# A change to a kernel

A Trainium2 kernel in raw Bass. Each change is traced through the code before it is run; then its result is given, and at the end why.

## The inputs

From the reference program:

~~~python
kernel_name = 'mk_vit_tower_d4_tok_img768_r4_b3973d'
~~~

The reference program's inputs, by name, type and shape:

~~~text
x: float32 [16, 3, 96, 96]
L0_tok_W: float32 [192, 768]
L0_tok_b: float32 [192]
L0_tok_pos: float32 [1, 36, 192]
L0_attn_W_attn: float32 [192, 576]
L0_attn_b_attn: float32 [576]
L0_attn_W_proj: float32 [192, 192]
L0_attn_b_proj: float32 [192]
L0_ffn_router_w: float32 [192, 8]
L0_ffn_router_b: float32 [8]
L0_ffn_w1: float32 [8, 192, 512]
L0_ffn_w2: float32 [8, 192, 512]
L0_ffn_w3: float32 [8, 512, 192]
L1_attn_qkv_w: float32 [576, 192]
L1_attn_proj_w: float32 [192, 192]
L1_attn_proj_b: float32 [192]
L1_ffn_qkv_w: float32 [192, 2304]
L1_ffn_qkv_b: float32 [2304]
L1_ffn_q_norm_w: float32 [64]
L1_ffn_q_norm_b: float32 [64]
L1_ffn_k_norm_w: float32 [64]
L1_ffn_k_norm_b: float32 [64]
L1_ffn_wg_w: float32 [192, 10]
L1_ffn_wg0_w: float32 [192, 2]
L1_ffn_wg1_w: float32 [192, 2]
L1_ffn_proj_w: float32 [768, 192]
L1_ffn_proj_b: float32 [192]
L2_attn_gamma: float32 [192]
L2_attn_beta: float32 [192]
L2_attn_w_qkv: float32 [192, 2304]
L2_attn_w_out: float32 [768, 192]
L2_attn_b_out: float32 [192]
L2_ffn_w_router: float32 [8, 192]
L2_ffn_expert_bias: float32 [8]
L2_ffn_Wg: float32 [8, 384, 192]
L2_ffn_Wu: float32 [8, 384, 192]
L2_ffn_Wd: float32 [8, 192, 384]
L2_ffn_sg: float32 [384, 192]
L2_ffn_su: float32 [384, 192]
L2_ffn_sd: float32 [192, 384]
L3_attn_Wq: float32 [192, 192]
L3_attn_bq: float32 [192]
L3_attn_Wk: float32 [192, 192]
L3_attn_bk: float32 [192]
L3_attn_Wv: float32 [192, 192]
L3_attn_bv: float32 [192]
L3_attn_Wo: float32 [192, 192]
L3_attn_bo: float32 [192]
L3_ffn_router_w: float32 [16, 192]
L3_ffn_w1: float32 [192, 3072]
L3_ffn_w2: float32 [3072, 192]
~~~

## The kernel

This version passes the check below. Parts that the changes do not touch are left out, as marked.

~~~python
from contextlib import ExitStack
import numpy as np
import concourse.bass as bass
from concourse import mybir
ALU = mybir.AluOpType
ACT = mybir.ActivationFunctionType
F32 = mybir.dt.float32
BF16 = mybir.dt.bfloat16
X = mybir.AxisListType.X
B, N, C = 16, 36, 192
NC_ = 2
CR = (128, C - 128)
CB = (CR[0], CR[1] + 1)
TP = 96
NG = B * N // TP
TAU = 3
HB = 8
HN = HB * N
NB = N // TAU
TOKF = 768 // 128
# ... lines 21 to 23 left out
class Attn:
    def __init__(self, name, heads_of_group, dim, slot, stride, token_major, rope=False, qk_norm=False,
# ... lines 26 to 32 left out
        self.mask, self.gated, self.double_ln = mask, gated, double_ln
# ... lines 34 to 37 left out
        self.units = 2 * self.ng
        self.paired = dim == 16 and not token_major
        self.lag = 1 if token_major else 0
        self.first_out = max(self.ng + self.lag + 4, self.units + 1 if token_major else 0)
    def unit(self, u):
        return u % self.ng, u // self.ng
class Moe:
# ... lines 45 to 51 stand in the diff
    def unit(self, u):
        return u // self.per, u // self.chunks % 2, u % self.chunks
    def expert(self, u):
        s, _, ch = self.unit(u)
        return self.owner[s * self.chunks + ch]
    def weighted(self, u):
        return self.expert(u) < self.experts
    def at(self, i):
        n = i - (self.units - 2 * self.per)
        if n < 0:
            return i
        half, slot, ch = n // (2 * self.chunks), n // self.chunks % 2, n % self.chunks
        return self.units - 2 * self.per + slot * self.per + half * self.chunks + ch
    def place(self, u):
        return next(i for i in range(self.units) if self.at(i) == u)
    def half_end(self, j):
        return self.units - (1 - j) * 2 * self.chunks
    def run(self, i):
        return sum(self.starts_run(v) for v in range(i + 1)) - 1
    def starts_run(self, i):
        u, before = self.at(i), self.at(i - 1) if i else 0
        return i == 0 or (self.expert(u), self.unit(u)[1]) != (self.expert(before), self.unit(before)[1])
A0 = Attn("l0a", 3, 16, 32, N, True, rope=True, mask="causal")
A1 = Attn("l1f", 2, 64, 64, N, True, qk_norm=True, gated=True)
A2 = Attn("l2a", 2, 64, 64, N, False, double_ln=True)
# ... lines 77 to 83 stand in the diff
A0.then, A1.then, A2.then, A3.then = M0, None, M2, M3
UNIT0 = {a.name: sum(x.units for x in ATTNS[:i]) for i, a in enumerate(ATTNS)}
TM0 = {A0.name: 0, A1.name: A0.units}
V0 = {a.name: sum(2 * x.vpieces for x in ATTNS[:i]) for i, a in enumerate(ATTNS)}
MU0 = {m.name: sum(x.units for x in MOES[:i]) for i, m in enumerate(MOES)}
MS0 = {m.name: sum(x.slots for x in MOES[:i]) for i, m in enumerate(MOES)}
SG0 = {M0.name: 0, M2.name: M0.units}
AM0 = {m.name: sum(x.weighted(u) for x in MOES[:i] for u in range(x.units)) for i, m in enumerate(MOES)}
SLOTS = [(m, s) for m in MOES for s in range(m.slots)]
RING = 2
PARTS = 9
WG_ = 1024
GRP = 14
STAGES = [("attn", A0), ("moe", M0), ("grid", None), ("attn", A1), ("attn", A2), ("moe", M2), ("attn", A3), ("moe", M3)]
XT0_N = [2 * sum(1 for k, a in STAGES[:i] if k != "attn" or a.tm) for i in range(len(STAGES))]
# ... lines 99 to 104 stand in the diff
def pieces(a, i):
    n = 4 if a.tm else 3
    return range(a.vpieces * (i - 1) // n, a.vpieces * i // n) if 1 <= i <= n else ()
def second_half(stage, a):
    return {A0: 3, A1: 4, A2: 6, A3: 3}[a]
# ... lines 110 to 117 left out
    return sum(SLOTS[i][0].per for i in range(n + 1))
# ... lines 119 to 123 left out
def bass_vit_tower(nc, t, out):
    with ExitStack() as ctx:
        def sb(name, shape, dt=F32):
            return ctx.enter_context(nc.sbuf_tensor(name, shape, dt))
        def sem(name):
            return ctx.enter_context(nc.semaphore(name))
        PS = ctx.enter_context(nc.psum_tensor("PS", [128, 8, 512], F32))
# ... lines 131 to 134 left out
        def Y(g):
            return PS[0:TP, (2, 2, 3, 0, 0, 1)[g], (g % TAU % 2) * C:(g % TAU % 2 + 1) * C]
        H = sb("H", [TP, NG, C])
        XN = sb("XN", [TP, NG, 256])
        XT = sb("XT", [128, NC_, B * N])
        ACC = sb("ACC", [128, NG, C])
        BIG = sb("BIG", [128, TOKF * B * N])
        OT = sb("OT", [128, 6 * B * N])
# ... lines 143 to 151 left out
        nhalf = sb("nhalf", [128, 16])
# ... lines 153 to 178 left out
        rl = sb("rl", [128, 4, 16 * 16])
# ... lines 180 to 182 left out
        maxp = sb("maxp", [TP, NG])
        top8 = sb("top8", [TP, NG, 8])
# ... lines 185 to 192 left out
        with ExitStack() as place:
            def sb1(name, shape, dt=F32):
                return place.enter_context(nc.sbuf_tensor(name, shape, dt))
            QB = [sb1(f"QB{r}", [128, HB, 128]) for r in range(2)]
            KS = [sb1(f"KS{r}", [128, HN]) for r in range(2)]
            VS = sb1("VS", [128, HB, 768])
            ES = [sb1(f"ES{r}", [128, HN]) for r in range(2)]
            PN = [sb1(f"PN{r}", [128, HB, VW]) for r in range(2)]
# ... lines 201 to 207 stand in the diff
            return af(m, m.at(m.half_end(j) - 1 - part))
        def weight(m, e, j):
            if m is M2:
                flat = wqkv["l1f"][:, :, :].rearrange("p c f -> p (c f)")
            elif e < 6:
                flat = BIG
# ... lines 214 to 227 left out
        S = {n: sem(n) for n in (
            "in_first", "in_const", "gu_in0", "gu_in1", "dn_in0", "dn_in1", "out_written", "h_out",
            "centred", "patch_summed", "pads",
            "ln_stats", "ln_rstd", "ln_normed", "ln_turned", "xt0_ready", "xt1_ready", "xv0_ready", "xv1_ready",
# ... lines 232 to 238 stand in the diff
            "comb_made", "ct_ready", "ct_sb", "cb_ready", "cb_sb0", "cb_sb1", "f_sb", "ysum_ready",
            "grid_ready", "grid_sb", "grid_product", "grid_s", "grid_e", "grid_o", "grid_turned", "grid_osb",
# ... lines 241 to 252 left out
        def xt_copy(copy, c, j, grid):
            k, cols = CR[c], slice(HN * j, HN * (j + 1))
# ... lines 255 to 263 left out
        def turned(j, c, lo, hi):
            return PS[lo:hi, 4 + 2 * j + c, 0:HN]
# ... lines 266 to 282 left out
        def _(sp):
            for k in range(TOKF):
                sp.dma_start(WTOK[:, k, :], t["wtok"][:, k, :]).then_inc(in_patch[k], 16)
                sp.dma_start(BIG[:, k * B * N:(k + 1) * B * N], t["patch"][:, k, :]).then_inc(in_patch[k], 16)
            def qkv(a):
                for c in range(NC_):
                    sp.dma_start(wqkv[a.name][0:CB[c], c, :], t[f"wqkv_{a.name}_{c}"]).then_inc(in_att[a.name], 16)
# ... lines 290 to 336 left out
            for j in range(2):
                sp.wait_ge(S["h_out"], j + 1)
                sp.dma_start(out.rearrange("b n f -> (b n) f").rearrange("(j p t) f -> j p (t f)", j=2, t=TAU)[j],
                             H[:, TAU * j:TAU * (j + 1), :].rearrange("p t f -> p (t f)")).then_inc(S["out_written"], 16)
            sp.wait_ge(S["out_written"], 32)
        @block.tensor
        def _(pe):
            mm, tr = nc.tensor.matmul, nc.tensor.transpose
            def turn(k, j):
                moe = STAGES[k][0] == "moe"
                for tau in range(TAU):
                    if tau == 0:
                        pe.wait_ge(S["ln_normed"], 2 * k + j + 1)
                    for c in range(NC_):
                        x = XN[:, TAU * j + tau, c * 128:c * 128 + CR[c]]
                        last = tr(PS[0:CR[c], 4 + 2 * j + c, tau * TP:(tau + 1) * TP], x, cst[0:TP, 0:TP])
                        if moe and c:
                            last = mm(PS[64:128, 5 + 2 * j, tau * TP:(tau + 1) * TP], x, cst[0:TP, 0:TP],
                                      start=True, stop=True)
                last.then_inc(S["ln_turned"], 1)
            def wait_xt(k, j):
                pe.wait_ge(S["xt0_ready"], XT0_N[k] + j + 1)
                pe.wait_ge(S["xt1_ready"], 2 * k + j + 1)
            def wait_xv(a, j):
                pe.wait_ge(S["xv0_ready"], 2 * XV_N[a.name] + j + 1)
# ... lines 362 to 370 stand in the diff
            def moe(m, stage):
                u0, mi = MU0[m.name], MOES.index(m)
                def hidden(u):
                    s, j, ch = m.unit(u)
                    U, r, cols = u0 + u, s % RING, slice(HN * j, HN * (j + 1))
                    if ch == 0 and j == 0:
                        pe.wait_ge(S["gu_lo"], 2 * (slot_index(m, s) + 1))
# ... lines 378 to 385 stand in the diff
                        o = PS[:, 2 * k + u % 2, 0:HN]
                        w = slice((k * m.chunks + ch) * 128, (k * m.chunks + ch + 1) * 128)
                        mm(o, WH[r][:, 0, w], XH[:, cols], start=True, stop=False)
                        mm(o, WH[r][:, 0, w], XL[:, cols], start=False, stop=False)
                        mm(o, WL[r][:, 0, w], XH[:, cols], start=False, stop=False)
                        mm(o, WH[r][:, 1, w], X1[:, cols], start=False, stop=False)
                        last = mm(o, WL[r][:, 1, w], X1[:, cols], start=False, stop=True)
# ... lines 393 to 400 left out
                def spread(e, j, bank):
                    mm(PS[:, bank, 0:HN], picks(m, e), CT[:, HN * j:HN * (j + 1)],
                       start=True, stop=True).then_inc(S["cb_ready"], 1)
                def spread_both(e):
                    if e == 0:
                        pe.wait_ge(S["ct_sb"], mi + 1)
                    for j in range(2):
                        if e >= 1:
                            pe.wait_ge(cb_sb[j], 8 * mi + e)
                        spread(e, j, 6 + j)
# ... lines 411 to 417 left out
                def down(i):
# ... lines 419 to 421 left out
                    pe.wait_ge(S["ah_lo"], I + 1)
# ... lines 423 to 433 left out
                    mm(FB(j, 0), W[:, 0:128], lo, start=False, stop=final)
                    mm(FB(j, 1), both, lo, start=False, stop=final).then_inc(S["w3_done"], 1)
                def by_tokens(j):
                    f1, f2 = summed(m, j, 0), summed(m, j, 1)
                    pe.wait_ge(S["f_sb"], 4 * mi + 2 * j + 2)
                    for tau in range(TAU):
                        bank, o = 4 + 2 * j + tau // 2, tau % 2 * C
                        rows = slice(tau * TP, (tau + 1) * TP)
# ... lines 442 to 457 stand in the diff
                        down(u - m.lag)
                    if u - m.lag == m.half_end(0) + 2:
                        by_tokens(0)
                if stage + 1 < len(STAGES):
                    turn(stage + 1, 0)
                by_tokens(1)
            def attention(a, stage):
                u0 = UNIT0[a.name]
                W, P2 = wqkv[a.name], wp[a.name]
                def gate_logits():
# ... lines 468 to 472 left out
                    last.then_inc(S["logits"], 1)
                def token_major(u):
# ... lines 475 to 480 left out
                    if g == 0:
                        wait_xt(stage, j)
# ... lines 483 to 489 left out
                def qk(u):
                    g, j = a.unit(u)
                    U = u0 + u
                    if a.tm:
                        pe.wait_ge(S["tm_done"], TM0[a.name] + u + 1)
                    if a.gated and u == 0:
                        pe.wait_ge(S["r_shift"], 2)
# ... lines 497 to 530 left out
                def scores(u):
                    U = u0 + u
# ... lines 533 to 547 left out
                def turn_probs(u):
                    U = u0 + u
# ... lines 550 to 556 left out
                def mix(u):
                    U = u0 + u
# ... lines 559 to 583 left out
                for i in range(a.units + lag + 4):
# ... lines 585 to 603 left out
                    if i == a.first_out:
                        pe.wait_ge(S["o_sb"], u0 + a.ng)
# ... lines 606 to 611 left out
                    if late == 2:
                        pe.wait_ge(S["o_sb"], u0 + a.units - 2)
# ... lines 614 to 616 left out
                pe.wait_ge(S["s_taken"], u0 + a.units)
                turn(stage + 1, 0)
                pe.wait_ge(S["o_sb"], u0 + a.units)
                output(range(TAU, NG), range(a.ng - 2, a.ng)).then_inc(S["y_ready"], 1)
            def grid_attention(stage):
                pe.wait_ge(in_att["grid"], 48)
                for i in range(NG):
# ... lines 624 to 626 left out
                    if ks == 0:
                        wait_xt(stage, j)
# ... lines 629 to 635 left out
                pe.wait_ge(S["grid_sb"], NG)
# ... lines 637 to 669 left out
        def _(act):
            activation = nc.scalar.activation
            def evac_xt(k, kind, a, j):
# ... lines 673 to 676 left out
                act.wait_ge(S["ln_turned"], 2 * k + j + 1)
                if kind != "attn" or a.tm:
                    xt_copy(copy, 0, j, kind == "grid").then_inc(S["xt0_ready"], 1)
                if kind == "attn":
                    copy(xv_half(0, j, 128).rearrange("k b (m t) -> k t b m", t=TAU),
                         PS[:, 4 + 2 * j, 0:HN].rearrange("k (t b m) -> k t b m", t=TAU, b=HB)).then_inc(S["xv0_ready"], 1)
            def evac_split(k, m, j):
                def copy(o, i):
                    return activation(o, i, ACT.Copy)
                mi, cols = MOES.index(m), slice(HN * j, HN * (j + 1))
                act.wait_ge(S["ln_turned"], 2 * k + j + 1)
                if j == 0:
                    copy(XT[:, 0, cols], turned(j, 0, 0, 128)).then_inc(S["xt0_ready"], 1)
                copy(XT[0:64, 1, cols], turned(j, 1, 0, 64)).then_inc(S["xt1_ready"], 1)
                if j == 1:
                    act.wait_ge(S["xt0_ready"], XT0_N[k] + 2)
                copy(XH[:, cols], turned(j, 0, 0, 128)).then_inc(S["x_high"], 1)
                copy(X1[:, cols], turned(j, 1, 0, 128)).then_inc(S["x1_high"], 1)
            def up_high(m, s, part):
# ... lines 696 to 700 left out
                activation(WH[r][:, part, 0:m.width], RG[r][:, part, 0:m.width], ACT.Copy).then_inc(S["gu_hi"], 1)
            def down_high(m, s):
# ... lines 703 to 706 left out
                activation(DW[r][:, 0:m.chunks, 0:C], RD[r][:, 0:m.chunks * C].rearrange("p (k f) -> p k f", f=C),
                           ACT.Copy).then_inc(S["dn_hi"], 1)
            def moe(m, k):
                u0, mi = MU0[m.name], MOES.index(m)
                def gate(u):
                    U = u0 + u
                    act.wait_ge(S["g_ready"], U + 1)
                    if m.up:
                        if SG0[m.name] + u >= 2:
# ... lines 716 to 723 stand in the diff
                    if m.weighted(u):
                        act.wait_ge(S["am_ready"], mixed(m, i))
                    else:
                        act.wait_ge(S["a_ready"], u0 + u + 1)
                    if I >= PARTS:
                        act.wait_ge(S["w3_done"], I - PARTS + 1)
                    activation(AH[I % PARTS][:, :], af(m, u), ACT.Copy).then_inc(S["ah_hi"], 1)
                def weights_turned():
                    act.wait_ge(S["ct_ready"], mi + 1)
                    e2 = 2 * m.experts
                    activation(CT[0:e2, :].rearrange("p (j n) -> p j n", j=2), PS[0:e2, 4:7:2, 0:HN],
                               ACT.Copy).then_inc(S["ct_sb"], 1)
# ... lines 736 to 754 stand in the diff
                    if u >= m.lag and v == 1 and s < m.slots:
                        down_high(m, s)
                for j in range(2):
# ... lines 758 to 763 stand in the diff
            def attention(a, stage):
                u0 = UNIT0[a.name]
                def keys(u):
                    U = u0 + u
# ... lines 768 to 770 left out
                    if a.tm:
                        o = KS[u % 2][0:a.fq, :].rearrange("f (p t) -> f t p", t=TAU)
                        i = PS[0:a.fq, 1, 0:HN].rearrange("f (t p) -> f t p", t=TAU)
                    else:
# ... lines 775 to 781 stand in the diff
                                              PS[rows, 1, 0:HN // 2].rearrange("f (i n) -> f i n", n=N), ACT.Copy)
                        last.then_inc(S["k_sb"], 1)
                        for h in range(a.hg):
                            last = activation(QB[u % 2][rows, 0:HB // 2, h * N:(h + 1) * N],
                                              PS[rows, 0, 0:HN // 2].rearrange("f (i n) -> f i n", n=N), ACT.Copy,
                                              scale=mh[rows, h:h + 1])
                        last.then_inc(S["q1_sb"], 1)
                    elif a.qk_norm:
                        activation(o, i, ACT.Identity, bias=qn[:, 3:4], scale=qn[:, 2:3]).then_inc(S["k_sb"], 1)
                    else:
                        activation(o, i, ACT.Copy).then_inc(S["k_sb"], 1)
                def queries(u):
                    U = u0 + u
                    if u == 0:
                        act.wait_ge(S["pads"], PADDED.index(a) + 1)
# ... lines 797 to 805 left out
                def vals(j, p):
                    act.wait_ge(S["v_ready"], V0[a.name] + j * a.vpieces + p + 1)
                    o = 384 * (p % a.vparts)
                    activation(VS[:, 4 * j + p // a.vparts, o:o + 384], PS[:, 4 + 2 * j + p % 2, 0:384],
                               ACT.Copy).then_inc(S["v_sb"], 1)
                def exps(u):
                    U = u0 + u
# ... lines 813 to 815 left out
                def probs_turned(u):
                    U = u0 + u
# ... lines 818 to 820 left out
                    view = lambda x: x.rearrange("p (i r) -> p i r", i=4)[:, :, 0:a.rows]
                    activation(view(PT[u % 2][:, :]), view(PS[:, 4, :]), ACT.Copy).then_inc(S["pt_sb"], 1)
                def outs(u):
                    U = u0 + u
# ... lines 825 to 827 left out
                    activation(OT[0:a.fv, o:o + HN].rearrange("f (i r n) -> f r i n", i=4, r=2),
                               OB[0:a.fv, :, :].rearrange("f r (i n) -> f r i n", i=4), ACT.Copy).then_inc(S["o_sb"], 1)
                def square(u):
# ... lines 831 to 835 left out
                    act.wait_ge(S["qk_ready"], u0 + u - 1)
                    activation(TX[u % 2][:, :], PSF[0:TP, 1024:1024 + TAU * 256], ACT.Copy).then_inc(S["tm_taken"], 1)
                lag = 1 if a.tm else 0
                for i in range(a.units + lag + 4):
# ... lines 840 to 861 left out
                        up_high(a.then, 0, i - 4)
                    if a.then and i == 6:
# ... lines 864 to 869 stand in the diff
                        evac_xt(stage, "grid", None, 1)
                    act.wait_ge(S["grid_ready"], i + 1)
                    activation(GQ[:, i * 576:(i + 1) * 576].rearrange("p (n w) -> p n w", n=2),
                               PS[0:TP, 2 * (i % 2):2 * (i % 2) + 2, 0:288], ACT.Copy).then_inc(S["grid_sb"], 1)
                for j in range(2):
                    act.wait_ge(S["grid_s"], j + 1)
                    e = sg1[:, 1, 0:108]
                    activation(e, e, ACT.Exp, scale=0.25).then_inc(S["grid_e"], 1)
                for g in range(NG):
                    act.wait_ge(S["grid_turned"], g + 1)
                    activation(GT[:, 3 * g * TP:3 * (g + 1) * TP], PS[0:64, 4 + g % 2, 0:3 * TP],
                               ACT.Copy).then_inc(S["grid_osb"], 1)
# ... lines 882 to 884 left out
            for i, (kind, arg) in enumerate(STAGES):
                if kind == "moe":
# ... lines 887 to 892 stand in the diff
                    attention(arg, i)
                    continue
                grid_attention(i)
        @block.vector
        def _(dve):
            V = nc.vector
            count = [0]
            def link(ins):
                count[0] += 1
                ins.then_inc(S["dve_step"], 1)
                dve.wait_ge(S["dve_step"], count[0])
            def statistics(n, src, j):
# ... lines 905 to 911 left out
                V.tensor_scalar(var[:, TAU * j:TAU * (j + 1)], mv[:, TAU * j:TAU * (j + 1), 1], EPS, None,
                                ALU.add).then_inc(S["ln_stats"], 1)
# ... lines 914 to 919 left out
            def evac_xt(k, kind, a, j):
# ... lines 921 to 924 left out
                dve.wait_ge(S["ln_turned"], 2 * k + j + 1)
                xt_copy(copy, 1, j, kind == "grid").then_inc(S["xt1_ready"], 1)
                if kind == "attn":
                    dve.wait_ge(S["xt1_ready"], 2 * k + j + 1)
                    V.tensor_copy(xv_half(1, j, CB[1]), XT[0:CB[1], 1, HN * j:HN * (j + 1)].rearrange("k (b n) -> k b n", b=HB)
                                  ).then_inc(S["xv1_ready"], 1)
            def layer_norm(k, j):
# ... lines 932 to 937 stand in the diff
                    link(normalised(n, H, j))
# ... lines 939 to 946 stand in the diff
                if kind != "moe":
                    evac_xt(k, kind, a, 0)
                layer_norm(k, 1)
                if kind != "moe":
                    evac_xt(k, kind, a, 1)
# ... lines 952 to 963 left out
            def split_x(m, j):
                mi, cols = MOES.index(m), slice(HN * j, HN * (j + 1))
                dve.wait_ge(S["x_high"], 2 * mi + j + 1)
                V.tensor_tensor(XL[:, cols], turned(j, 0, 0, 128), XH[:, cols].bitcast(F32),
                                ALU.subtract).then_inc(S["x_split"], 1)
                dve.wait_ge(S["x1_high"], 2 * mi + j + 1)
                V.tensor_tensor(X1[64:128, cols], turned(j, 1, 64, 128), X1[64:128, cols].bitcast(F32),
                                ALU.subtract).then_inc(S["x1_low"], 1)
            def softmax(rows, w, parts, logits, add=None):
                G = w[0]
                view = lambda k, o, n: rl[0:rows, k, 0:G * w[1]].rearrange("p (g e) -> p g e", g=G)[:, :, o:o + n]
# ... lines 975 to 979 left out
            def normalise(rows, w, parts, view, r):
                dve.wait_ge(S["r_exp"], r + 1)
                G = w[0]
                for n_, (o, n) in enumerate(parts):
                    link(V.tensor_reduce(rs[0:rows, n_, 0:G], view(1, o, n), X, ALU.add))
                    link(V.reciprocal(rs[0:rows, n_, 0:G], rs[0:rows, n_, 0:G]))
                    link(V.tensor_tensor(view(2, o, n), view(1, o, n),
                                         rs[0:rows, n_, 0:G].unsqueeze(2).to_broadcast([rows, G, n]), ALU.mult))
            def top_mask(dst, sel, rows, G, E, k):
# ... lines 989 to 991 left out
                other = sel.unsqueeze(2).to_broadcast(cube)
                own = sel.unsqueeze(3).to_broadcast(cube)
                V.tensor_tensor(r1, other, own, ALU.is_gt)
                link(V.tensor_tensor(r2, other, own, ALU.is_equal))
                link(V.tensor_tensor(r2, r2, tri[0:rows, 0:E, 0:E].unsqueeze(1).to_broadcast(cube), ALU.mult))
                link(V.tensor_tensor(r1, r1, r2, ALU.add))
                link(V.tensor_reduce(dst, r1, X, ALU.add))
                link(V.tensor_scalar(dst, dst, float(k), None, ALU.is_lt))
# ... lines 1000 to 1014 stand in the diff
                for g in range(NG):
# ... lines 1016 to 1025 stand in the diff
                    last = V.match_replace(mask[:, g, :], top8[:, g, :], chosen[:, g, :], -2.0e38)
                link(last)
                if m is M0:
                    V.tensor_scalar(CB2[:, :, 0:m.experts], mask, -1.0e38, None, ALU.is_lt).then_inc(S["comb_made"], 1)
                else:
                    link(V.tensor_scalar(mask, mask, -1.0e38, None, ALU.is_lt))
            def router_weights(m, view):
                e = m.experts
                probs, c = view(2, 0, e), view(3, 0, e)
# ... lines 1035 to 1043 left out
            def centre(n):
# ... lines 1045 to 1049 left out
                m = cw[0:CB[c], 4 * n:4 * (n + 1)]
                link(V.tensor_reduce(m, w, X, ALU.add))
                link(V.tensor_scalar(m, m, -1.0 / 64, None, ALU.mult))
                last = V.tensor_tensor(w, w, m.unsqueeze(2).to_broadcast([CB[c], 4, 64]), ALU.add)
                if n == NC_ * A1.ng - 1:
                    last.then_inc(S["centred"], 1)
            def moe(m, k):
                u0, mi = MU0[m.name], MOES.index(m)
# ... lines 1058 to 1065 stand in the diff
                    dve.wait_ge(S["a_ready"], u0 + u + 1)
                    dve.wait_ge(S["cb_ready"], 16 * mi + m.run(i) + 1)
                    V.tensor_tensor(af(m, u), af(m, u), PS[:, 2 + m.run(i) % 2, 0:HN], ALU.mult).then_inc(S["am_ready"], 1)
                def low(i):
                    u, I = m.at(i), u0 + i
                    dve.wait_ge(S["ah_hi"], I + 1)
                    V.tensor_tensor(AL[I % PARTS][:, :], af(m, u), AH[I % PARTS][:, :].bitcast(F32),
                                    ALU.subtract).then_inc(S["ah_lo"], 1)
# ... lines 1074 to 1095 stand in the diff
                        low(u - m.lag + 1)
                    s, v = u // m.per, u % m.per
                    if s + 1 < m.slots and v in (1, 3):
# ... lines 1099 to 1104 left out
            def stream(k, j):
                kind, a = STAGES[k - 1] if k else ("patch", None)
# ... lines 1107 to 1114 left out
                elif kind == "moe":
                    dve.wait_ge(S["ysum_ready"], 2 * MOES.index(a) + j + 1)
# ... lines 1117 to 1124 left out
                    else:
# ... lines 1126 to 1128 left out
                        if a is M3:
# ... lines 1130 to 1132 left out
                else:
                    dve.wait_ge(S["y_ready"], 2 * y + j + 1)
                    dve.wait_ge(S["bias_added"], y + 1)
# ... lines 1136 to 1142 stand in the diff
                parts = [(0, 10), (10, 2), (12, 2)]
                last, view = softmax(128, (HB, GRP), parts, logits)
                last.then_inc(S["r_shift"], 1)
                normalise(128, (HB, GRP), parts, view, 1)
                p, m10 = view(2, 0, 10), view(3, 0, 10)
                top_mask(m10, p, 128, HB, 10, 2)
                link(V.tensor_tensor(m10, m10, p, ALU.mult))
# ... lines 1150 to 1163 left out
            def attention(a, stage):
                u0 = UNIT0[a.name]
                def token_major(u):
# ... lines 1167 to 1170 left out
                    if a.rope:
                        if u >= 2:
                            dve.wait_ge(S["qk_ready"], u0 + u - 1)
# ... lines 1174 to 1179 left out
                        V.tensor_tensor(tx, tx, t2, ALU.add).then_inc(S["tm_done"], 1)
                    else:
                        dve.wait_ge(S["tm_rstd"], u + 1)
                        dve.wait_ge(S["tm_taken"], u + 1)
                        V.tensor_tensor(tx.rearrange("p (h d) -> p h d", d=64), tx.rearrange("p (h d) -> p h d", d=64),
                                        ssq[:, 2, :].unsqueeze(2).to_broadcast([TP, 12, 64]),
                                        ALU.mult).then_inc(S["tm_done"], 1)
                def mean_square(u):
                    dve.wait_ge(S["tm_square"], u + 1)
                    link(V.tensor_reduce(ssq[:, 0, :], T2[:, :].rearrange("p (h d) -> p h d", d=64), X, ALU.add))
                    V.tensor_scalar(ssq[:, 1, :], ssq[:, 0, :], 1.0 / 64, EPS, ALU.mult, ALU.add).then_inc(S["tm_sum"], 1)
# ... lines 1191 to 1198 stand in the diff
                        last = V.tensor_scalar(QB[u % 2][0:a.fq, 0:HB // 2, h * N:(h + 1) * N],
                                               PS[0:a.fq, 0, 0:HN // 2].rearrange("f (i n) -> f i n", n=N),
                                               mh[0:a.fq, h:h + 1], None, ALU.mult)
                    for h in range(0 if a.paired else a.hg):
                        o, i = q_views(a, u, h)
                        last = V.tensor_scalar(o, i, mh[0:a.fq, 3 + h:4 + h], None, ALU.mult)
                    last.then_inc(S["q_sb"], 1)
                def shift(u):
                    U = u0 + u
# ... lines 1208 to 1220 left out
                def norm(u):
                    U = u0 + u
# ... lines 1223 to 1233 left out
                    if u == 0 and a in PADDED:
                        dve.wait_ge(S["pads"], PADDED.index(a) + 1)
                    if U >= 2:
                        dve.wait_ge(S["pt_ready"], U - 1)
                    V.tensor_tensor(PN[u % 2][0:a.rows, :, 0:N], e, inv.unsqueeze(2).to_broadcast([a.rows, HB, N]),
                                    ALU.mult).then_inc(S["p_sb"], 1)
# ... lines 1240 to 1320 left out
        def _(pool):
            G = nc.gpsimd
            count = [0]
            def link(ins):
                count[0] += 1
                ins.then_inc(S["pool_step"], 1)
                pool.wait_ge(S["pool_step"], count[0])
            G.memset(nhalf[:, :], -0.5)
            link(G.memset(tri[:, :, :], 1.0))
            link(G.affine_select(out=tri[:, :, :], in_=tri[:, :, :], compare_op=ALU.is_gt, fill=0.0, base=0,
                                 pattern=[[1, 16], [-1, 16]], channel_multiplier=0))
# ... lines 1332 to 1340 stand in the diff
                double, moe = kind == "attn" and arg.double_ln, kind == "moe"
                if arg is A0 or arg is A1:
                    pads(arg)
                for j in range(2):
                    for second in range(2 if double else 1):
                        pool.wait_ge(S["ln_stats"], n + 1)
                        r = rstd[:, TAU * j:TAU * (j + 1)]
                        G.tensor_tensor(r, var[:, TAU * j:TAU * (j + 1)], nhalf[0:TP, 0:TAU], ALU.pow).then_inc(S["ln_rstd"], 1)
# ... lines 1349 to 1353 left out
                if kind != "moe":
                    pool.wait_ge(S["ln_normed"], 2 * i + 2)
                    G.tensor_tensor(H[:, :, :], H[:, :, :], bias[:, 1 + y, :].unsqueeze(1).to_broadcast([TP, NG, C]),
                                    ALU.add).then_inc(S["bias_added"], 1)
                    y += 1
                    if kind == "grid":
                        pool.wait_ge(S["grid_sb"], NG)
                        prod, q, k = grid_product(1)
                        G.tensor_tensor(prod.rearrange("p (q k f) -> p q k f", q=3, k=3), q, k,
                                        ALU.mult).then_inc(S["grid_product"], 1)
                elif arg.up:
                    mi, u0 = MOES.index(arg), MU0[arg.name]
                    for n_ in range(arg.units):
# ... lines 1367 to 1370 left out
                        pool.wait_ge(S["a_ready"], u0 + u + 1)
                        pool.wait_ge(cb_sb[j], 8 * mi + e + 1)
                        G.tensor_tensor(af(arg, u), af(arg, u), weight(arg, e, j), ALU.mult).then_inc(S["am_ready"], 1)
                if kind == "attn" and arg.qk_norm:
                    for u in range(arg.units):
                        pool.wait_ge(S["tm_sum"], u + 1)
                        G.tensor_tensor(ssq[:, 2, :], ssq[:, 1, :], nhalf[0:TP, 0:12], ALU.pow).then_inc(S["tm_rstd"], 1)
def layouts(a):
# ... lines 1379 to 1390 left out
    def attn(at, wq, wk, wv, wo, bq, bk, bv):
# ... lines 1392 to 1419 left out
    def moe(m, gate, up, down):
# ... lines 1421 to 1477 left out
~~~

## The check

Each version is built for the chip and then run in the instruction-level simulator with its race detector on. The run must end, and the outputs must be finite and agree with the reference within bounds. A version can fail by a data race, a semaphore race, a deadlock, NaN or inf, wrong values, a read of memory that it has not written, or a refusal by the build. The simulator fills memory that was never written with NaN and refuses most reads of bytes that still belong to an earlier tile. The race detector takes semaphore waits and drains, with what follows from them, as order. Queue order serves between TensorE's matmuls and transposes, except in the row-tile case below; on another engine it does not order a compute instruction's write after an earlier compute instruction's read, whatever the distance. It also counts as data races, when nothing orders them, two engines on one PSUM bank and 32-partition quadrant, reads included; two matmuls from different row tiles of one tiling mode into one bank and quadrant; and two Pool instructions in which different Q7 cores both read or both write the same 16 partitions, the cores being counted from each operand's start partition. A wait on an engine's compute instruction covers its earlier compute instructions. Most reads of SBUF or PSUM bytes last written under another tensor's name are refused, padding included.

## Change 1, to the kernel above

~~~diff
--- before.py
+++ after.py
@@ -45,7 +45,9 @@
     def __init__(self, name, slots, chunks, up, act, experts, topk, owner, lag):
         self.name, self.slots, self.chunks, self.up, self.act = name, slots, chunks, up, act
         self.experts, self.topk, self.owner, self.lag = experts, topk, owner, lag
-        self.gated = 4 if up else 6
+        self.gated = {"l0f": 7, "l2f": 8, "l3f": 14}[name]
+        self.rings = 1 if name == "l0f" else 2
+        self.second = 2 if up else 3
         self.per = chunks * 2
         self.units = slots * self.per
         self.width = chunks * 128 * (2 if up else 1)
@@ -77,7 +79,7 @@
 A3 = Attn("l3a", 3, 16, 32, N, False, mask="band")
 ATTNS = [A0, A1, A2, A3]
 M0 = Moe("l0f", 8, 4, True, ACT.Silu, 8, 1, [s for s in range(8) for _ in range(4)], 12)
-M2 = Moe("l2f", 9, 3, True, ACT.Silu, 8, 2, [e for e in [8, *range(8)] for _ in range(3)], 12)
+M2 = Moe("l2f", 9, 3, True, ACT.Silu, 8, 2, [e for e in [8, *range(8)] for _ in range(3)], 14)
 M3 = Moe("l3f", 6, 4, False, ACT.Gelu_apprx_tanh, 16, 8,
          list(range(8)) + [8 + e for e in range(8) for _ in range(2)], 20)
 MOES = [M0, M2, M3]
@@ -99,6 +101,7 @@
 PADDED = [A0, A1, A3]
 ROUTER = {"l0f": (0, 8), "l2f": (2, 8), "l3f": (3, 16)}
 LN0 = [2 * i + 2 * sum(1 for k, a in STAGES[:i] if k == "attn" and a.double_ln) for i in range(len(STAGES))]
+TAKEN = [2 * sum(1 for k, _ in STAGES[:i] if k == "attn") for i in range(len(STAGES) + 1)]
 YN = [sum(1 for k, _ in STAGES[:i] if k != "moe") for i in range(len(STAGES) + 1)]
 XV_N = {"l0a": 0, "l1f": 1, "l2a": 2, "l3a": 3}
 CONSTS = ["ident", "posb", "bias0", "mh", "rope", "masks", "bias", "gb", "qn", "ebias", "wr0", "wr1", "wr2", "wr3", "sel"]
@@ -201,7 +204,7 @@
             PT = [sb1(f"PT{r}", [128, 512]) for r in range(2)]
             TX = [sb1(f"TX{r}", [TP, TAU * 256]) for r in range(2)]
         def af(m, u):
-            rings = (OT, BIG)[0:1 if m.up else 2]
+            rings = (OT, BIG)[0:m.rings]
             k = u % (12 * len(rings))
             return rings[k // 12][:, k % 12 * HN:(k % 12 + 1) * HN]
         def summed(m, j, part):
@@ -232,7 +235,7 @@
             "x_high", "x1_high", "x1_low", "x_split",
             "tm_ready", "tm_square", "tm_taken", "tm_sum", "tm_rstd", "tm_done", "qk_ready", "q_sb", "q1_sb", "k_sb", "v_ready", "v_sb",
             "s_ready", "s_taken", "e_ready", "p_sb", "pt_ready", "pt_sb", "o_ready", "o_sb", "y_ready",
-            "bias_added",
+            "bias_added", "y_taken", "qk_pads",
             "logits", "gates_made", "gates_in", "r_shift", "r_exp",
             "g_ready", "sg_ready", "a_ready", "am_ready", "ah_hi", "ah_lo", "w3_done",
             "gu_hi", "gu_lo", "dn_hi", "dn_lo",
@@ -362,9 +365,11 @@
                 pe.wait_ge(S["xv1_ready"], 2 * XV_N[a.name] + j + 1)
             def router(i, e, stage, j):
                 wait_xt(stage, j)
+                if j == 0:
+                    pe.wait_ge(S["x_split"], 2 * MOES.index(STAGES[stage][1]) + 1)
                 for g in range(TAU * j, TAU * (j + 1)):
                     for c in range(NC_):
-                        last = mm(PS[0:TP, 3, g * e:(g + 1) * e], XT[0:CB[c], c, g * TP:(g + 1) * TP],
+                        last = mm(PS[0:TP, 4, g * e:(g + 1) * e], XT[0:CB[c], c, g * TP:(g + 1) * TP],
                                   wr[i][0:CB[c], c, :], start=(c == 0), stop=(c == NC_ - 1))
                 if j == 1:
                     last.then_inc(S["logits"], 1)
@@ -378,8 +383,8 @@
                     if s == 0 and ch == 0:
                         pe.wait_ge(S["x_split"], 2 * mi + j + 1)
                         pe.wait_ge(S["x1_low"], 2 * mi + j + 1)
-                    if u == 1:
-                        pe.wait_ge(S["r_shift"], ROUTER[m.name][0] + 1)
+                    if u == 0:
+                        pe.wait_ge(S["y_taken"], TAKEN[stage])
                     if U >= 2:
                         pe.wait_ge(S["a_ready"], U - 1)
                     for k in range(2 if m.up else 1):
@@ -442,16 +447,18 @@
                         tr(PS[0:TP, bank, o:o + 128], f1[:, rows], cst[:, :])
                         last = mm(PS[0:TP, bank, o + 128:o + C], f2[:, rows], sel[:, 24:], start=True, stop=True)
                     last.then_inc(S["ysum_ready"], 1)
-                router(*ROUTER[m.name], stage, 0)
-                turn(stage, 1)
-                router(*ROUTER[m.name], stage, 1)
                 for u in range(m.units + m.lag):
                     if u < m.units:
                         hidden(u)
+                    if u == 1:
+                        router(*ROUTER[m.name], stage, 0)
+                        turn(stage, 1)
+                    if u == m.second:
+                        router(*ROUTER[m.name], stage, 1)
                     if u == m.gated:
                         turn_weights()
-                    if m.up and 2 <= u - m.gated < 10:
-                        spread_both(u - m.gated - 2)
+                    if m.up and 1 <= u - m.gated < 9:
+                        spread_both(u - m.gated - 1)
                     if not m.up and 0 <= u - m.lag + 4 < m.units and m.starts_run(u - m.lag + 4):
                         spread_run(u - m.lag + 4)
                     if u >= m.lag:
@@ -716,8 +723,8 @@
                             act.wait_ge(S["a_ready"], U - 1)
                         activation(SG[u % 2][:, :], PS[:, u % 2, 0:HN], m.act).then_inc(S["sg_ready"], 1)
                     else:
-                        if u >= 24:
-                            act.wait_ge(S["ah_lo"], u0 + m.place(u - 24) + 1)
+                        if u >= 12 * m.rings:
+                            act.wait_ge(S["ah_lo"], u0 + m.place(u - 12 * m.rings) + 1)
                         activation(af(m, u), PS[:, u % 2, 0:HN], m.act).then_inc(S["a_ready"], 1)
                 def high(i):
                     u, I = m.at(i), u0 + i
@@ -736,19 +743,23 @@
                 def spread(e):
                     act.wait_ge(S["cb_ready"], 16 * mi + 2 * e + 1)
                     activation(weight(m, e, 0), PS[:, 6, 0:HN], ACT.Copy).then_inc(cb_sb[0], 1)
-                for j in range(2):
-                    evac_split(k, m, j)
-                router_exp(ROUTER[m.name][0], NG * m.experts, TP)
+                evac_split(k, m, 0)
                 for u in range(m.units + m.lag):
                     if u < m.units:
                         gate(u)
+                    if u == 1:
+                        evac_split(k, m, 1)
+                    if u == 3 and m is not M0:
+                        router_tanh(ROUTER[m.name][0], NG * m.experts)
+                    if u == m.units and m is M0:
+                        router_exp(ROUTER[m.name][0], NG * m.experts, TP)
                     s, v = u // m.per, u % m.per
                     if s + 1 < m.slots and v in (0, 2):
                         up_high(m, s + 1, v // 2)
                     if u == m.gated:
                         weights_turned()
-                    if m.up and 2 <= u - m.gated < 10:
-                        spread(u - m.gated - 2)
+                    if m.up and 1 <= u - m.gated < 9:
+                        spread(u - m.gated - 1)
                     if 0 <= u - m.lag + 2 < m.units:
                         high(u - m.lag + 2)
                     s, v = (u - m.lag) // m.per + 1, (u - m.lag) % m.per
@@ -758,6 +769,9 @@
                     act.wait_ge(S["w3_done"], u0 + m.half_end(j))
                     for part in range(2):
                         activation(summed(m, j, part), FB(j, part), ACT.Copy).then_inc(S["f_sb"], 1)
+            def router_tanh(i, w):
+                act.wait_ge(S["r_shift"], i + 1)
+                activation(rl[0:TP, 1, 0:w], rl[0:TP, 0, 0:w], ACT.Tanh, scale=1.0 / 16).then_inc(S["r_exp"], 1)
             def router_exp(i, w, rows):
                 act.wait_ge(S["r_shift"], i + 1)
                 activation(rl[0:rows, 1, 0:w], rl[0:rows, 0, 0:w], ACT.Exp).then_inc(S["r_exp"], 1)
@@ -775,7 +789,7 @@
                         o, i = KS[u % 2][0:a.fq, :], PS[0:a.fq, 1, 0:HN]
                     if a.paired:
                         if u == 0:
-                            act.wait_ge(S["pads"], PADDED.index(a) + 1)
+                            act.wait_ge(S["qk_pads"], 1)
                         for r in range(2):
                             rows = slice(VW * r, VW * r + a.fq)
                             last = activation(KS[u % 2][rows, :].rearrange("f (i r n) -> f i r n", r=2, n=N)[:, :, r],
@@ -864,6 +878,12 @@
                         down_high(a.then, 0)
                     if a is A0 and i == 7:
                         activation(selr[:, :], sel[:, 0:24], ACT.Copy)
+            def clear_pairs():
+                zero = nhalf[:, 0:1].to_broadcast([128, 4 * 128])
+                for r in range(2):
+                    activation(QB[r][:, 0:HB // 2, :].rearrange("p i n -> p (i n)"), zero, ACT.Copy, scale=0.0)
+                    last = activation(KS[r][:, :], zero[:, 0:HN], ACT.Copy, scale=0.0)
+                last.then_inc(S["qk_pads"], 1)
             def grid_attention(stage):
                 for i in range(0, NG):
                     if i == 3:
@@ -887,6 +907,8 @@
                     moe(arg, i)
                     continue
                 y += 1
+                if arg is A3:
+                    clear_pairs()
                 evac_xt(i, kind, arg, 0)
                 if kind == "attn":
                     act.wait_ge(S["in_const"], 16 * (len(consts) - FIRST))
@@ -932,6 +954,8 @@
                 kind, a = STAGES[k]
                 double = kind == "attn" and a.double_ln
                 n = LN0[k] + (2 if double else 1) * j
+                if j == 1 and kind == "moe":
+                    split_x(a, 0)
                 stream(k, j)
                 if double:
                     statistics(n, H, j)
@@ -939,8 +963,6 @@
                     n += 1
                 src = XN if double else H
                 statistics(n, src, j)
-                if j == 1 and kind == "moe":
-                    split_x(a, 0)
                 normalised(n, src, j).then_inc(S["ln_normed"], 1)
             def second_half_in(k):
                 kind, a = STAGES[k]
@@ -1000,15 +1022,27 @@
             def router_shift(m):
                 r, e = ROUTER[m.name]
                 dve.wait_ge(S["logits"], r + 1)
-                logits = PS[0:TP, 3, 0:NG * e].rearrange("p (g e) -> p g e", g=NG)
+                logits = PS[0:TP, 4, 0:NG * e].rearrange("p (g e) -> p g e", g=NG)
                 last, view = softmax(TP, (NG, e), [(0, e)], logits)
                 last.then_inc(S["r_shift"], 1)
                 return view
+            def powers_of_e(view, r, e):
+                dve.wait_ge(S["r_exp"], r + 1)
+                x = view(1, 0, e)
+                link(V.tensor_scalar(x, x, -1.0, 1.0, ALU.mult, ALU.add))
+                link(V.reciprocal(x, x))
+                link(V.tensor_scalar(x, x, 2.0, -1.0, ALU.mult, ALU.add))
+                for _ in range(3):
+                    link(V.tensor_tensor(x, x, x, ALU.mult))
             def router_probs(m, view):
                 r, e = ROUTER[m.name]
-                normalise(TP, (NG, e), [(0, e)], view, r)
-                probs = view(2, 0, e)
-                chosen = probs
+                if m is M0:
+                    dve.wait_ge(S["r_shift"], r + 1)
+                    chosen = view(0, 0, e)
+                else:
+                    powers_of_e(view, r, e)
+                    normalise(TP, (NG, e), [(0, e)], view, r)
+                    probs = chosen = view(2, 0, e)
                 if m is M2:
                     chosen = view(0, 0, e)
                     link(V.tensor_tensor(chosen, probs, ebias[:, :].unsqueeze(1).to_broadcast([TP, NG, e]), ALU.add))
@@ -1016,10 +1050,13 @@
                     last = V.max(top8[:, g, :], chosen[:, g, :])
                 link(last)
                 if m.topk < 8:
-                    if m is M0:
-                        V.tensor_copy(maxp[:, :], top8[:, :, 0])
                     link(V.memset(top8[:, :, m.topk:], -3.0e38))
                 return chosen
+            def largest(m, view):
+                r, e = ROUTER[m.name]
+                dve.wait_ge(S["r_exp"], r + 1)
+                link(V.tensor_reduce(maxp[:, :], view(1, 0, e), X, ALU.add))
+                link(V.reciprocal(maxp[:, :], maxp[:, :]))
             def router_mask(m, view, chosen):
                 mask = view(3, 0, m.experts)
                 for g in range(NG):
@@ -1058,8 +1095,8 @@
                 def product(u):
                     U = u0 + u
                     dve.wait_ge(S["sg_ready"], SG0[m.name] + u + 1)
-                    if u >= 12:
-                        dve.wait_ge(S["ah_lo"], u0 + m.place(u - 12) + 1)
+                    if u >= 12 * m.rings:
+                        dve.wait_ge(S["ah_lo"], u0 + m.place(u - 12 * m.rings) + 1)
                     V.tensor_tensor(af(m, u), SG[u % 2][:, :], PS[:, 2 + u % 2, 0:HN], ALU.mult).then_inc(S["a_ready"], 1)
                 def weigh(i):
                     u = m.at(i)
@@ -1074,22 +1111,27 @@
                 def spread(e):
                     dve.wait_ge(S["cb_ready"], 16 * mi + 2 * e + 2)
                     V.tensor_copy(weight(m, e, 1), PS[:, 7, 0:HN]).then_inc(cb_sb[1], 1)
-                cols = slice(HN, 2 * HN)
-                dve.wait_ge(S["ln_turned"], 2 * k + 2)
-                V.tensor_copy(XT[:, 0, cols], turned(1, 0, 0, 128)).then_inc(S["xt0_ready"], 1)
-                split_x(m, 1)
-                view = router_shift(m)
+                def second_half_split():
+                    dve.wait_ge(S["ln_turned"], 2 * k + 2)
+                    V.tensor_copy(XT[:, 0, HN:], turned(1, 0, 0, 128)).then_inc(S["xt0_ready"], 1)
+                    split_x(m, 1)
                 for u in range(m.units + m.lag):
-                    if u == 0:
-                        chosen = router_probs(m, view)
                     if m.up and u < m.units:
                         product(u)
-                    if u == 0:
+                    if u == 1:
+                        second_half_split()
+                    if u == 3:
+                        view = router_shift(m)
+                    if u == 4:
+                        chosen = router_probs(m, view)
+                    if u == 5:
                         router_mask(m, view, chosen)
-                    if u == 1 and m is not M0:
+                    if u == 6 and m is not M0:
                         router_weights(m, view)
-                    if m.up and 2 <= u - m.gated < 10:
-                        spread(u - m.gated - 2)
+                    if u == m.units + 4 and m is M0:
+                        largest(m, view)
+                    if m.up and 1 <= u - m.gated < 9:
+                        spread(u - m.gated - 1)
                     if not m.up and 0 <= u - m.lag + 3 < m.units:
                         weigh(u - m.lag + 3)
                     if 0 <= u - m.lag + 1 < m.units:
@@ -1136,7 +1178,12 @@
                     g = TAU * j
                     flat = H[:, g:g + 2, :].rearrange("p g f -> p (g f)")
                     V.tensor_tensor(flat, PS[0:TP, 2 - 2 * j, 0:2 * C], flat, ALU.add)
-                    link(V.tensor_tensor(H[:, g + 2, :], Y(g + 2), H[:, g + 2, :], ALU.add))
+                    last = V.tensor_tensor(H[:, g + 2, :], Y(g + 2), H[:, g + 2, :], ALU.add)
+                    if kind == "attn":
+                        last.then_inc(S["y_taken"], 1)
+                        dve.wait_ge(S["y_taken"], TAKEN[k - 1] + j + 1)
+                    else:
+                        link(last)
             def gates(a):
                 dve.wait_ge(S["logits"], 2)
                 logits = PS[:, 0, 0:HB * GRP].rearrange("p (g e) -> p g e", g=HB)
@@ -1191,8 +1238,8 @@
                 def queries(u):
                     U = u0 + u
                     dve.wait_ge(S["qk_ready"], U + 1)
-                    if u == 0 and a in PADDED:
-                        dve.wait_ge(S["pads"], PADDED.index(a) + 1)
+                    if u == 0 and a.paired:
+                        dve.wait_ge(S["qk_pads"], 1)
                     if U >= 2:
                         dve.wait_ge(S["s_ready"], U - 1)
                     for h in range(a.hg if a.paired else 0):
@@ -1332,9 +1379,6 @@
             def pads(a):
                 for r in range(2):
                     last = G.memset(PN[r][:, :, N:], 0.0)
-                    if a.paired:
-                        G.memset(QB[r][:, :, :], 0.0)
-                        last = G.memset(KS[r][:, :], 0.0)
                 last.then_inc(S["pads"], 1)
             y = n = 0
             for i, (kind, arg) in enumerate(STAGES):
~~~

### Trace

1. Hunks in order.
 - `Moe.__init__`: `gated` becomes 7/8/14; new `rings` (1/2/2) and `second` (2/2/3).
 - M2 `lag` 12 to 14.
 - New `TAKEN`.
 - `af`: ring count from `m.rings`, so M2 gains BIG.
 - Semaphores `y_taken`, `qk_pads`.
 - Router logits move from bank 3 to bank 4, with a wait on `x_split`.
 - `hidden(0)` waits on `y_taken`; the `r_shift` wait at u=1 goes.
 - PE loop: router halves and `turn(stage, 1)` enter the loop; `spread_both` at gated+1..gated+8.
 - ACT: ring wait, `evac_split(1)` at u=1, `router_tanh` at u=3, M0's `router_exp` at u=64, `spread` shifted.
 - `clear_pairs` zeroes QB and KS on ACT; Pool's memsets go.
 - DVE: `split_x(a, 0)` moves before `stream`; `powers_of_e`, `largest`, `second_half_split`; router steps at u=3..6; `y_taken` replaces a link.

2. `y_taken`. An attention stage k-1 gives two increments, j=0 and 1. DVE waits `TAKEN[k - 1] + j + 1`. The `TAKEN` values before stages 0..7 are 0,2,2,2,4,6,6,8, so M0 (stage 1) waits 2, M2 (stage 5) waits 6 and M3 (stage 7) waits 8. Totals match. The increment sits on the `Y(g + 2)` add and the check lets its wait cover the earlier `flat` add. Both reads of banks 0..3 therefore precede `hidden(0)`; bank 3 holds no logits now, so the removed `r_shift` wait has nothing left to guard.

3. Bank 4 as logits. Does the router write over data still being read? `turned(0,0)` is bank 4. ACT copies XT, then XH with `x_high`; DVE reads bank 4 in `split_x(m,0)` after `x_high` and increments `x_split`. The line `pe.wait_ge(S["x_split"], 2 * MOES.index(STAGES[stage][1]) + 1)` closes it. The other half uses banks 6 and 7. `turn_weights` follows comb_made, made after DVE read the logits.

4. Deadlock at the loop's start. PE: hidden(0), hidden(1), router 0, turn 1. These need ACT's `evac_split(0)`, DVE's early `split_x`, and `stream(k,1)`. DVE's new place for `split_x` waits on `x_high`, fed by `turn(k,0)`, which PE issues before the last `output` or `by_tokens(1)`. No cycle. At u=1 ACT runs gate(1), then `evac_split(1)`, waiting on `xt0_ready` from DVE's u=1 copy; DVE's product(1) needs gate(1), already issued. M2's hidden(3) is the first j=1 unit; its `x_split` comes from DVE u=1. Router 1 comes at u=2 (M3: u=3), `router_shift` at DVE u=3, tanh at ACT u=3, probabilities at DVE u=4. Acyclic.

5. During `second_half_split`, DVE copies bank 6 while ACT reads bank 7; ACT's bank-6 XH copy waits on `xt0_ready`. DVE then reads bank 6 after `x_high` and bank 7 after `x1_high`. No pair is open.

6. Arithmetic. t=tanh(x/16) gives 2/(1-t)-1 = e^(x/8), and three squarings give e^x. For M0, the shifted logits have the probabilities' order; the top probability is 1/sum(exp), which `largest` forms at u=68, inside 76 trips. `r_exp` counts: M0 raises it to 1 before A1's gates, M2 waits 3, M3 waits 4. Consistent.

7. Rings. M2's k runs 0..23; product(24) waits for `place(0)`, whose low runs at DVE u=13. M0 keeps 12: product(12) needs low(0), at u=11. BIG is 3456 floats wide, exactly 12*288. M2's weights come from `wqkv["l1f"]`, so BIG is free of them. M2's `summed` are units 50, 49 and 53, 52, whose slots are 2, 1 and 5, 4: still OT, with no later unit on them.

8. `clear_pairs`. nhalf is a whole [128,16] memset, ordered before ACT by the layer-norm chain. SBUF operands with a zero step and an immediate scale are ordinary; the result is a finite zero. ACT comes after M2's final `w3_done` wait, so PE has finished AH, AL, XH and WH reads. `by_tokens(1)` reads `summed`, in OT. Both paired consumers wait on `qk_pads`; the increment is after all four writes. The upper half of QB stays unzeroed, but printed paired writes use only `0:HB // 2`. The score lines are left out.

9. Spread against down. Spreads use banks 6 and 7. M0: PE spreads e=0..7 at u=8..15, first j=1 down is i=4 at u=16. M2: u=9..16, i=3 at u=17. PE order is right in both, and M2's new lag of 14 gives that gap. `by_tokens(0)` uses banks 4,5 while half 1 still accumulates, so FB(1,·) is presumably 6,7.

10. Is ACT's last copy out of bank 6 ordered before that down? M0: ACT `spread(7)` is at u=15, but high(4) is at u=14, because `high(u - m.lag + 2)`. DVE's low(4) at u=15 follows its own spread(7), which covers bank 7, but it waits only for `ah_hi` from u=14. product(15) waits on gate(15), issued before `spread(7)` in that trip. hidden(16)'s `a_ready` wait needs only product(14). So no printed wait covers bank 6. M2 is alike: spread(7) at u=16, high(3) at u=15. Before the change M2 had spread(7) at u=13 just ahead of high(3) in the same trip, and M0 was u=13 against 14: the implicit cover existed then and is gone now. The Trainium skill says PSUM is to be guarded by bank and quadrant, with unsynchronised pairs in error.

11. Could `down` itself wait on `cb_sb`? Its body is mostly left out (lines 419-421 and 423-433), FB's definition too. A direct wait `cb_sb >= 8*mi+8` before the first j=1 matmul would close it; that code is not shown. `spread_both(7)` waits only for e=6.

12. M3: turn_weights at u=14 precedes spread_run at u=16 and down at u=20; weights are made at DVE u=6. No new gap there.

13. Weighing. Counts, router arithmetic, rings and clearing close. The riskiest new access is the first half-1 down matmul on bank 6 against ACT's spread copy of e=7. Printed lines no longer order the pair, while the unseen body of `down` may. The forecast is a data race on that bank if that body holds no such wait, with a pass close behind.

Verdict before the run: it fails with a data race (chance of passing: 50 in 100).

### Result

The version passed the check. It also gave the right result on a Trainium2 chip.

## Why change 1 passed

A near version failed with a data race:

~~~text
RaceCondition: Single-core race (core 0)
READ(rl) without proper synchronization with prior op WRITE(rl) which is DVE instruction #160, but this READ is only synchronized with DVE instructions through #159.
Prior Instruction I-8009 : DVE TensorTensor wait:S[dve_step]>=55 out=[dt.float32@rl_set:[[1024, 96], [1, 48]]] in=[dt.float32@PS_set+2048:[[4096, 96], [1, 48]], dt.float32@rs_set:[[128, 96], [1, 6], [0, 8]]] op=AluOpType.subtract  update:S[r_shift]++1
Current Instruction I-8014 : DVE Max out=[dt.float32@top8_set:[[48, 96], [1, 8]]] in=[dt.float32@rl_set:[[1024, 96], [1, 8]]] 
~~~

From that version to this one (the hunks that bear on the fault; 6 others are left out):

~~~diff
--- before.py
+++ after.py
@@ -1030,4 +1038,5 @@
                 r, e = ROUTER[m.name]
                 if m is M0:
+                    dve.wait_ge(S["r_shift"], r + 1)
                     chosen = view(0, 0, e)
                 else:
~~~

Taking `normalise` out of M0's `router_probs` could most easily have broken the read of `rl` on DVE. `router_shift` ends with a subtract into `rl` carrying `last.then_inc(S["r_shift"], 1)`, not a `link`. For M0, `chosen = view(0, 0, e)` reads that result directly through `V.max(top8[:, g, :], chosen[:, g, :])`. The line that orders them is `dve.wait_ge(S["r_shift"], r + 1)`.

The near version lacks that line. Its message names the pair: TensorTensor subtract (I-8009, DVE #160, `update:S[r_shift]++1`) writes `rl`, and Max (I-8014) reads it while synchronized only through #159. The PSUM offset 2048 is bank 4 at 512 floats per bank, and 48 columns are six groups of eight experts, which fits M0 and M2. In M2 a linked add rewrites `chosen` before `V.max`, so this is M0's router.

The earlier kernel was protected by `normalise`, which waits on `r_exp`; ACT raises that only after waiting on `r_shift`. M2 and M3 keep the chain through `router_tanh` and `powers_of_e`. For M0, `r_exp` now comes near the loop's end.

The deciding rule, from the message and the VectorE page of the Trainium skill: program order, or the DRAIN, does not make a DVE read after a DVE write safe; a semaphore wait does.

The trace in hindsight. Step 6 went wrong by omission. It checked that M0's "shifted logits have the probabilities' order" and counted `r_exp`, but never asked what orders `V.max` after the subtract once `normalise` is skipped. The printed `if m is M0:` branch of `router_probs` shows both the lost `r_exp` wait and the new `r_shift` wait. Step 4 called the router order acyclic, which says nothing about this read.

Steps 10 and 13 carried the forecast: ACT's copy of bank 6 in `spread(7)` against the first half-1 `down`. The trip counts recount correctly: M0 has `spread(7)` at u=15 and high(4) at u=14, M2 has u=16 and u=15. The printed lines do not show the cover. Yet the checker reported no such race, so the passing version does not have that fault under it; what orders the pair, or whether `FB(1, ·)` lies on bank 6 at all, is not printed. Step 13 went from no cover in the printed lines to a verdict of a data race, and the run showed that verdict false.

To carry over. When a change removes a stage between a DVE write and a DVE read of the same buffer, find the semaphore wait that went with that stage and check that another wait covers the write before the read.
